# A change to a kernel

A Trainium2 kernel in raw Bass. Each change is traced through the code before it is run; then its result is given, and at the end why.

## The inputs

From the reference program:

~~~python
kernel_name = 'mk_decoder_postln_d2_seqx_r4_89a94b'
~~~

The reference program's inputs, by name, type and shape:

~~~text
x: float32 [8, 256, 512]
ctx_2048: float32 [8, 256, 512]
L0_attn_w_qkv: float32 [1536, 512]
L0_attn_w_out: float32 [512, 512]
L0_xattn_Wq: float32 [512, 512]
L0_xattn_bq: float32 [512]
L0_xattn_Wkv: float32 [512, 1024]
L0_xattn_bkv: float32 [1024]
L0_xattn_Wp: float32 [512, 512]
L0_xattn_bp: float32 [512]
L0_ffn_W0: float32 [2048, 512]
L0_ffn_bias0: float32 [2048]
L0_ffn_W1: float32 [512, 2048]
L0_ffn_bias1: float32 [512]
L1_attn_W_in: float32 [512, 1024]
L1_attn_conv_w: float32 [512, 512, 4]
L1_attn_conv_b: float32 [512]
L1_attn_W_x: float32 [512, 160]
L1_attn_W_dt: float32 [128, 512]
L1_attn_b_dt: float32 [512]
L1_attn_A_log: float32 [512, 16]
L1_attn_D: float32 [512]
L1_attn_W_out: float32 [512, 512]
L1_xattn_Wq: float32 [512, 512]
L1_xattn_Wg: float32 [512, 512]
L1_xattn_bg: float32 [512]
L1_xattn_Wkv: float32 [1024, 512]
L1_xattn_Wo: float32 [512, 512]
L1_ffn_gate: float32 [8, 512]
L1_ffn_expert_bias: float32 [8]
L1_ffn_w1: float32 [8, 256, 512]
L1_ffn_w2: float32 [8, 512, 256]
L1_ffn_w3: float32 [8, 256, 512]
L1_ffn_shared_w1: float32 [256, 512]
L1_ffn_shared_w2: float32 [512, 256]
L1_ffn_shared_w3: float32 [256, 512]
~~~

## The kernel

This version passes the check below. Parts that the changes do not touch are left out, as marked.

~~~python
from contextlib import ExitStack
import concourse.bass as bass
from concourse import mybir
F32 = mybir.dt.float32
F16 = mybir.dt.float16
BF16 = mybir.dt.bfloat16
F32R = mybir.dt.float32r
I32 = mybir.dt.int32
I16 = mybir.dt.int16
U8 = mybir.dt.uint8
ALU = mybir.AluOpType
ACT = mybir.ActivationFunctionType
AX = mybir.AxisListType
P = 128
B, S, D = 8, 256, 512
T = B * S
TT = T // P
TB = S // P
KD = D // P
H, HD = 16, 32
HQ = P // HD
EPS = 1e-5
SCALE = 1.0 / float(HD) ** 0.5
ROUND = 12582912.0
LN255 = 5.541263545158426
# ... lines 26 to 31 stand in the diff
    def __call__(self, ins):
        self.n += 1
        ins.then_inc(self.sem, 1)
        self.eng.wait_ge(self.sem, ONE + self.turn * self.per + self.n)
# ... lines 36 to 39 left out
        ins = v.bn_stats(ln.stats[:, t, :], y[:, t, :])
# ... lines 41 to 43 left out
def normalise_seen(v, chain, y, out, ln, n):
    for t in range(TB):
        ins = v.bn_aggr(ln.moments[:, t, :], ln.stats[:, t, :])
    chain(ins)
    v.tensor_scalar(ln.shifted[:, :], ln.moments[:, :, 1], EPS, None, ALU.add).then_inc(ln.shifted_ready, 1)
    v.wait_ge(ln.rstd_ready, ONE + n + 1)
    for t in range(TB):
        ins = v.tensor_scalar(out[:, t, :], y[:, t, :], ln.moments[:, t, 0:1], ln.rstd[:, t:t + 1],
                              ALU.subtract, ALU.mult)
    return ins
def inverse_root(g, ln, n):
    g.wait_ge(ln.shifted_ready, ONE + n + 1)
    g.tensor_tensor(ln.rstd[:, :], ln.shifted[:, :], ln.minus_half[:, :], ALU.pow).then_inc(ln.rstd_ready, 1)
# ... lines 57 to 59 left out
        self.moments = p.sb("moments", [P, TB, 2])
        self.shifted = p.sb("shifted", [P, TB])
        self.rstd = p.sb("rstd", [P, TB])
# ... lines 63 to 67 left out
def flat(a):
    return a.rearrange("p a b -> p (a b)")
# ... lines 70 to 78 left out
def to_features(pe, dst, w, at, xT, tiles=KD):
# ... lines 80 to 84 left out
def to_tokens(pe, dst, xT, w, at=0, width=D, tiles=KD, first=True, last=True):
# ... lines 86 to 92 left out
def inverse_roots(g, ln, count=B):
# ... lines 94 to 106 left out
def both_stored(stored, count):
    def wait(eng):
        for s in (0, 1):
            eng.wait_ge(stored[s], ONE + 16 * count)
# ... lines 111 to 122 left out
    def sb(self, name, shape, dt=F32):
        return self.stack.enter_context(self.nc.sbuf_tensor(f"{self.name}_{name}", shape, dt, side=self.side))
    def sb_scratch(self, name, shape, dt=F32):
        return self.scratch.enter_context(self.nc.sbuf_tensor(f"{self.name}_{name}", shape, dt, side=self.side))
    def ps(self, name, shape, dt=F32):
        return self.stack.enter_context(self.nc.psum_tensor(f"{self.name}_{name}", shape, dt))
    def sem(self, name, start=ONE):
        self.sems.append(self.nc.alloc_semaphore(name=f"{self.name}_{name}"))
        if start:
            self.nc.gpsimd.sem_inc(self.sems[-1], start)
        return self.sems[-1]
# ... lines 134 to 139 left out
        for sem in self.sems:
# ... lines 141 to 143 left out
def tokens(dram, b):
    return dram.rearrange("(b t p) d -> p b t d", p=P, t=TB)[:, bass.ds(b, 1), :, :].rearrange("p b t d -> p (b t) d")
# ... lines 146 to 150 left out
def self_attention(nc, A, x_in, x_out, hold):
    K, V, Y, Q = range(4)
    TURNS = 3 * KD + TB
    with Phase(nc, "sa", "left") as p:
        y_out = p.sb("y_out", [P, TB, D])
        y = p.sb("y", [P, TB, D])
        ln = Norm(p)
        consts = p.sem("consts"); mask_loaded = p.sem("mask_loaded"); w_loaded = [p.sem(f"w_{name}_loaded") for name in "qkv"]; wo_loaded = p.sem("wo_loaded")
        x_loaded = p.sem("x_loaded"); res_loaded = p.sem("res_loaded"); stored = p.sem("stored")
        wide_full = [p.sem(f"wide_full{i}") for i in (0, 1)]; wide_free = [p.sem(f"wide_free{i}") for i in (0, 1)]
        sc_ps = p.sem("sc_ps"); sc_read = p.sem("sc_read")
        neg_ready = p.sem("neg_ready"); prob_ready = p.sem("prob_ready"); normed = p.sem("normed")
# ... lines 163 to 169 stand in the diff
            v.wait_ge(ln.stats_seen, ONE + 2 * n)
            v.sem_inc(v_waited, 1)
            for t in range(TB):
                ins = v.bn_aggr(ln.moments[:, t, :], ln.stats[:, t, :])
            ins.then_inc(chain_y, 1)
            v.wait_ge(chain_y, ONE + n)
            v.tensor_scalar(ln.shifted[:, :], ln.moments[:, :, 1], EPS, None, ALU.add).then_inc(ln.shifted_ready, 1)
            v.wait_ge(ln.rstd_ready, ONE + n)
            v.wait_ge(stored, ONE + 16 * (n - 1))
            for t in range(TB):
                ins = v.tensor_scalar(y_out[:, t, :], y[:, t, :], ln.moments[:, t, 0:1], ln.rstd[:, t:t + 1],
# ... lines 181 to 187 left out
        def late_sync(sp):
            sp.wait_ge(y_done, ONE + B)
            sp.dma_start(tokens(x_out, B - 1), y_out[:, :, :]).then_inc(stored, 16)
# ... lines 191 to 194 left out
        ident = p.sb("ident", [P, P])
# ... lines 196 to 202 left out
        prob = [p.sb(f"prob{j}", [P, HQ, 3 * P]) for j in range(KD)]
        probT = [p.sb(f"probT{i}", [P, HQ, P]) for i in range(3)]
        top = p.sb("top", [P, HQ, 2])
        neg = [p.sb(f"neg{s}", [P, HQ, 2]) for s in (0, 1)]
# ... lines 207 to 214 stand in the diff
        tp = p.ps("tp", [P, HQ, P])
        block = p.block()
        def run(eng, step):
# ... lines 218 to 241 left out
        def _(sp):
            sp.dma_start(ident[:, :], A["ident"]).then_inc(consts, 16)
            sp.dma_start(x[:, :, :], tokens(x_in, 0)).then_inc(x_loaded, 16)
# ... lines 245 to 248 left out
            def step(n, s, post, back, after, later):
                if post:
                    sp.wait_ge(y_done, ONE + n - 1)
                    sp.dma_start(y[:, :, :], tokens(x_in, n - 1)).then_inc(res_loaded, 16)
                if later and not (isinstance(n, int) and n + 3 >= B):
                    sp.wait_ge(tp_ps, ONE + turn(n, 1, 3) + 1)
                    sp.dma_start(x[:, :, :], tokens(x_in, n + 3)).then_inc(x_loaded, 16)
                if post and not (isinstance(n, int) and n == B):
                    sp.wait_ge(y_done, ONE + n)
                    sp.dma_start(tokens(x_out, n - 1), y_out[:, :, :]).then_inc(stored, 16)
                if isinstance(n, int) and n == B - 3:
                    ahead.fetch_values(sp)
                if isinstance(n, int) and n == B - 2:
                    ahead.fetch(sp)
                    sp.wait_ge(stored, ONE + 32)
                    ahead.fetch_inputs(sp)
            run(sp, step)
# ... lines 266 to 282 stand in the diff
            def step(n, s, post, back, after, later):
                def scores(n, s, j):
                    pe.wait_ge(sc_read, ONE + n * KD + j)
                    if j == 0:
                        pe.wait_ge(wide_free[1], ONE + uses(n - 1, K) + 1)
                    for at, q_at, k_at, width in ((0, 0, 0, P), (P, P, 0, S)):
                        for r in range(HQ):
                            rows = slice(r * HD, (r + 1) * HD)
                            ins = pe.matmul(sc[:, r, at:at + width], q[s][rows, j, q_at:q_at + P],
                                            k[s][rows, j, k_at:k_at + width], start=True, stop=True,
                                            tile_position=(r * HD, 0))
                    ins.then_inc(sc_ps, 1)
                def turned(j, i, src):
                    pe.wait_ge(tp_sb, ONE + turn(n, j, i))
                    for r in range(HQ):
                        ins = pe.transpose(tp[:, r, :], src(r), ident[:, :])
# ... lines 299 to 303 left out
                def values(j):
# ... lines 305 to 308 left out
                    for to, t, part, start, stop in ((0, 0, 0, True, True), (1, 0, 1, True, False), (1, 1, 2, False, True)):
                        for r in range(HQ):
                            rows = slice(r * HD, (r + 1) * HD)
# ... lines 312 to 351 left out
                for j, use in enumerate((K, V, Y, Q)):
# ... lines 353 to 375 left out
                    if j < TB:
                        if later:
                            if j == 0:
                                pe.wait_ge(x_loaded, ONE + 16 * (n + 3))
# ... lines 380 to 386 left out
        def _(act):
# ... lines 388 to 397 left out
            def step(n, s, post, back, after, later):
                def keep(use, i):
# ... lines 400 to 405 left out
                    act.activation(out, src, ACT.Copy).then_inc(wide_free[i], 1)
# ... lines 407 to 415 left out
                for j, use in enumerate((K, V, Y, Q)):
# ... lines 417 to 428 left out
                    if back:
# ... lines 430 to 432 left out
                        act.activation(oT[s][:, j, :], oT_psum[:, :], ACT.Copy).then_inc(oT_sb, 1)
# ... lines 434 to 508 left out
def cross_projections(nc, A, x_in, keep):
    MOVES = 1 + TB * H // 8
    with Phase(nc, "xp", "right") as p:
# ... lines 512 to 522 left out
        x_loaded = [p.sem(f"x_loaded{s}") for s in (0, 1)]
# ... lines 524 to 533 left out
        def fetch(sp):
            sp.dma_start(keep.ident[:, :], A["ident"]).then_inc(consts, 16)
# ... lines 536 to 538 left out
        def fetch_values(sp):
            sp.dma_start(b_v[:, :], A["L0_xattn_bkv"][D:2 * D].rearrange("(k p) -> p k", p=P),
                         allow_slow_non_contiguous=True).then_inc(b_v_loaded, 16)
# ... lines 542 to 544 left out
        def load_x(sp, n, s):
            sp.dma_start(x[s][:, :, :], tokens(x_in, n)).then_inc(x_loaded[s], 16)
        def load_c(sp, n, s):
            sp.dma_start(cT[s][:, :, :], tiled(A["ctxT"])[:, :, bass.ds(n * S, S)]).then_inc(c_loaded[s], 16)
# ... lines 549 to 607 left out
        def _(pe):
# ... lines 609 to 632 left out
            def step(n, s, has_move):
# ... lines 634 to 642 left out
                pe.wait_ge(x_loaded[s], ONE + (n - s) * 8 + 16)
# ... lines 644 to 671 left out
            for i in range(B):
# ... lines 673 to 676 left out
                for t in range(TB):
                    for m in range(KD):
                        at = (i * TB + t) * P
# ... lines 680 to 683 left out
        def _(act):
            act.wait_ge(consts, ONE + 48)
            act.activation(keep.ident_b[:, :], keep.ident[:, :], ACT.Copy).then_inc(ident_b_ready, 1)
# ... lines 687 to 699 left out
            def step(n, s, has_move):
# ... lines 701 to 705 left out
                act.activation(flat(xT[:, :, :]), flat(wide[0][:, :, :]), ACT.Copy).then_inc(xT_sb, 1)
# ... lines 707 to 717 left out
        def _(v):
# ... lines 719 to 721 left out
            def step(n, s, has_move):
# ... lines 723 to 741 left out
                into, at = (vT[0], n * S) if static else (vT[1], (n - B // 2) * S)
# ... lines 743 to 758 left out
            def quarter(i, m):
                at = i % 2 * 2 * S
# ... lines 761 to 801 left out
def cross_heads(nc, keep):
    with Phase(nc, "xh", "left") as p:
# ... lines 804 to 812 left out
        waited = p.sem("waited"); v_ready = p.sem("v_ready")
        loaded = [p.sem(f"loaded{s}") for s in range(SLOTS)]; sp_waited = p.sem("sp_waited")
        def load(sp, h, s):
            for a in range(3):
                rows = slice(a * HD, (a + 1) * HD)
# ... lines 818 to 878 left out
        def _(pe):
# ... lines 880 to 884 left out
            def score_to_see(h, s, t, k, fresh=False):
                out, at, n = look(t, k)
# ... lines 887 to 1020 left out
def cross_output(nc, A, x_in, x_out, keep):
    with Phase(nc, "xo", "right") as p:
        y_out = [p.sb(f"y_out{s}", [P, TB, D]) for s in (0, 1)]
        ln = Norm(p)
# ... lines 1025 to 1029 left out
        x_loaded = [p.sem(f"x_loaded{s}") for s in (0, 1)]
        stored = [p.sem(f"stored{s}") for s in (0, 1)]
# ... lines 1032 to 1161 left out
def gelu_ffn(nc, A, x_in, x_out, hold):
# ... lines 1163 to 1166 left out
    with Phase(nc, "gf", "left") as p:
        hold.conv_at = (nc.sbuf_base + 31) // 32 * 32
        w0 = [p.sb(f"w0_{i}", [P, KD, F], F32R) for i in (0, 1)]
        w1 = [[p.sb(f"w1_first{i}", [P, KF // 2, D], F32R) for i in (0, 1)]]
        y_out = p.sb("y_out", [P, 2, TB, D])
        ln = Norm(p)
        b0 = p.sb("b0", [P, KF])
        b1 = p.sb("b1", [P, D])
        ident = p.sb("ident", [P, P])
        x = [p.sb("x0", [P, TB, D])]
        whole = [p.sb_scratch(f"whole{i}", [P, CHUNK]) for i in (0, 1)]
# ... lines 1178 to 1181 left out
        x_loaded = [p.sem(f"x_loaded{s}") for s in (0, 1)]
        x_free = [p.sem(f"x_free{s}") for s in (0, 1)]
        stored = [p.sem(f"stored{s}") for s in (0, 1)]
        xT_ps = p.sem("xT_ps"); xT_half = p.sem("xT_half"); xT_sb = p.sem("xT_sb")
        hid_ps = p.sem("hid_ps"); hid_half = p.sem("hid_half"); hid_sb = p.sem("hid_sb")
        y_ps = p.sem("y_ps"); y_read = p.sem("y_read"); y_done = p.sem("y_done"); chain_v = p.sem("chain_v")
        chunks = [(A["W0T"], c) for c in range(KD)] + [(A["W1T"], c) for c in range(KD)]
# ... lines 1189 to 1192 left out
        def fetch(sp):
            sp.dma_start(ident[:, :], A["ident"]).then_inc(consts, 16)
            sp.dma_start(b1[:, :], over_partitions(A["L0_ffn_bias1"], D)).then_inc(consts, 16)
            sp.dma_start(b0[:, :], A["L0_ffn_bias0"].rearrange("(k p) -> p k", p=P),
                         allow_slow_non_contiguous=True).then_inc(consts, 16)
# ... lines 1198 to 1220 left out
        p.fetch, p.fetch_inputs, p.fetch_chunk, p.chunks = fetch, fetch_inputs, fetch_chunk, len(chunks)
# ... lines 1222 to 1241 left out
        p.sb("unused", [P, TB, D], F16)
# ... lines 1243 to 1387 left out
SUMMED = P + HQ
def state_space(nc, A, x_in, x_out, hold):
# ... lines 1390 to 1400 left out
    with Phase(nc, "ss", "right") as p:
# ... lines 1402 to 1404 left out
        ln = Norm(p)
        w_x = p.sb("w_x", [P, KD, DT + 2 * N])
        ident = p.sb("ident", [P, P])
# ... lines 1408 to 1415 left out
        x_loaded = p.sem("x_loaded"); res_loaded = p.sem("res_loaded"); stored = p.sem("stored")
# ... lines 1417 to 1424 left out
        def fetch(sp):
            sp.dma_start(ident[:, :], A["ident"]).then_inc(consts, 16)
            sp.dma_start(w_in[:, :, :], tiled(A["L1_attn_W_in"])).then_inc(w_loaded, 16)
            for tile, name in ((b_conv, "L1_attn_conv_b"), (b_dt, "L1_attn_b_dt"), (skip, "L1_attn_D")):
                sp.dma_start(tile[:, :], A[name].rearrange("(k p) -> p k", p=P),
                             allow_slow_non_contiguous=True).then_inc(consts, 16)
# ... lines 1431 to 1469 left out
        xs = [p.sb(f"xs{s}", [P, KD, S]) for s in (0, 1)]
# ... lines 1471 to 1482 left out
        hold.kv = [flat(a[:, :, :])[:, 0:KD * SUMMED] for a in (delta[0], du[0])]
# ... lines 1484 to 1508 left out
        def place(s, j):
# ... lines 1510 to 1568 left out
        def _(pe):
            pe.wait_ge(consts, ONE + 80)
            pe.wait_ge(w_loaded, ONE + 16)
            def step(q, s, post, back, mid, front):
# ... lines 1573 to 1616 left out
                def piece(k):
# ... lines 1618 to 1729 left out
                    else:
                        if front:
                            wait_read(pe, q, s, XC1)
                            if static and n == -2:
                                pe.wait_ge(padded, ONE + 1)
# ... lines 1735 to 1763 left out
                def results(t):
# ... lines 1765 to 1811 left out
        def _(act):
            act.wait_ge(consts, ONE + 80)
            act.activation(flat(a[:, :, :]), flat(a[:, :, :]), ACT.Exp).then_inc(a_exp, 1)
            def step(q, s, post, back, mid, front):
                n = q * 2 + s
                static = isinstance(q, int)
                def decays(q, s, k):
                    c = chunk_of(q, s, k)
                    if k == 0:
                        act.wait_ge(delta_ready, ONE + q * 2 + s + 1)
                        if isinstance(q, int) and q * 2 + s == 0:
                            act.wait_ge(a_ready, ONE + 1)
                            act.wait_ge(padded, ONE + 1)
# ... lines 1825 to 1836 left out
                def copy(out, src, j):
                    act.activation(out, src, ACT.Copy).then_inc(freed[place(s, j)], 1)
# ... lines 1839 to 1843 left out
                def early_keep(b, j, last_j):
                    at = (KD - 1) * SUMMED
                    copy(hold.kv[b][:, 0:at], wait_filled(act, q, s, j)[:, 0:at], j)
                    copy(hold.kv[b][:, at:], wait_filled(act, q, s, last_j)[:, 0:SUMMED], last_j)
                def early_features(t, j):
                    src = wait_filled(act, q, s, j)
                    act.activation(early_exp[:, t, :], src[:, :], ACT.Relu, scale=-1.0)
                    act.activation(early_relu[:, t, :], src[:, :], ACT.Relu).then_inc(freed[place(s, j)], 1)
                    wait_read(act, q, s, j)
                    act.activation(early_exp[:, t, :], early_exp[:, t, :], ACT.Exp, scale=-1.0).then_inc(keys_ready, 1)
                for k in range(N):
                    if k == 2 and mid:
# ... lines 1856 to 1861 left out
                        convolved(src, (0, 1)).then_inc(freed[place(1 - s, CONV_A)], 1)
                    if k == 6:
                        if mid:
                            convolved(wait_filled(act, q, s, CONV_B), (2, 3)).then_inc(freed[place(s, CONV_B)], 1)
# ... lines 1866 to 1909 left out
                    if k == 10 and mid:
                        for i in (0, 1):
# ... lines 1912 to 1918 left out
                            ins.then_inc(freed[place(s, Z + i)], 1)
                        wait_read(act, q, s, Z + 1)
                        act.activation(flat(soft[:, :, :]), flat(soft[:, :, :]), ACT.Exp, scale=-1.0).then_inc(exp_z, 1)
                        act.wait_ge(exp_z, ONE + n + 2)
                        act.activation(flat(soft[:, :, :]), flat(soft[:, :, :]), ACT.Ln, bias=1.0).then_inc(ln_z, 1)
# ... lines 1924 to 1940 left out
                    if k == 14 and mid:
                        for t in range(TB):
                            src = wait_filled(act, q, s, GATE + t)
                            act.activation(gate[1 - s][:, t, :], src[:, :], ACT.Silu).then_inc(freed[place(s, GATE + t)], 1)
# ... lines 1945 to 1993 left out
        def _(v):
# ... lines 1995 to 1999 left out
            ins.then_inc(padded, 1)
            v.wait_ge(a_exp, ONE + 1)
            v.tensor_scalar(flat(a[:, :, :]), flat(a[:, :, :]), -1.0, None, ALU.mult).then_inc(a_ready, 1)
            def step(q, s, post, back, mid, front):
                n = q * 2 + s
                static = isinstance(q, int)
                def scan(k):
# ... lines 2007 to 2009 left out
                    v.tensor_tensor_scan(flat(state[k % RING][:, :, :]), flat(decay[k % RING][:, :, :]),
                                         flat(state[k % RING][:, :, :]), 0.0, ALU.mult, ALU.add).then_inc(scanned, 1)
# ... lines 2012 to 2021 left out
                for k in range(N):
# ... lines 2023 to 2029 left out
                    if k in (8, 10) and post:
# ... lines 2031 to 2034 left out
                        v.tensor_tensor(y[:, t, :], src[:, :], y[:, t, :], ALU.add).then_inc(freed[place(s, j)], 1)
# ... lines 2036 to 2050 left out
def linear_attention(nc, A, x_in, x_out, hold):
    SMALL = 1e-6
    with Phase(nc, "la", "left") as p:
        assert (nc.sbuf_base + 31) // 32 * 32 == hold.conv_at
        p.sb("under_w_conv", [P, KD * KD * D])
        ln = Norm(p)
        ident = p.sb("ident", [P, P])
        mask = p.sb("mask", [P, SUMMED])
        consts = p.sem("consts"); w_loaded = p.sem("w_loaded"); kv_loaded = p.sem("kv_loaded"); ones_set = p.sem("ones_set")
        x_loaded = [p.sem(f"x_loaded{s}") for s in (0, 1)]
        c_loaded = [p.sem(f"c_loaded{s}") for s in (0, 1)]
        x_free = [p.sem(f"x_free{s}") for s in (0, 1)]
        stored = [p.sem(f"stored{s}") for s in (0, 1)]
# ... lines 2064 to 2068 left out
        oT_ps = p.sem("oT_ps"); oT_sb = p.sem("oT_sb"); y_ps = p.sem("y_ps"); y_read = p.sem("y_read"); y_done = p.sem("y_done")
# ... lines 2070 to 2079 left out
        def load_c(sp, n, s):
            sp.dma_start(cT[s][:, :, :], tiled(A["ctxT"])[:, :, bass.ds(n * S, S)]).then_inc(c_loaded[s], 16)
        def load_x(sp, n, s):
            sp.dma_start(x[s][:, :, :], tokens(x_in, n)).then_inc(x_loaded[s], 16)
        def fetch(sp):
            sp.dma_start(ident[:, :], A["ident"]).then_inc(consts, 16)
# ... lines 2086 to 2094 left out
        def late_vector(v):
            last = Chain(v, chain_y, 3, B - 1)
            last.n = 1
            normalise(v, last, y, y_out[1], ln, B - 1).then_inc(y_done, 1)
# ... lines 2099 to 2101 left out
        def late_sync(sp):
            sp.wait_ge(y_done, ONE + B)
            sp.dma_start(tokens(x_out, B - 1), y_out[1][:, :, :]).then_inc(stored[1], 16)
# ... lines 2105 to 2110 left out
        y_out = [p.sb(f"y_out{s}", [P, TB, D]) for s in (0, 1)]
# ... lines 2112 to 2134 left out
        def _(sp):
# ... lines 2136 to 2150 left out
            for n in range(B - 1):
# ... lines 2152 to 2154 left out
                if n == B - 2:
                    ahead.fetch(sp)
                    for s in (0, 1):
                        sp.wait_ge(stored[s], ONE + 16)
                    ahead.fetch_inputs(sp)
                sp.wait_ge(y_done, ONE + n + 1)
                sp.dma_start(tokens(x_out, n), y_out[n % 2][:, :, :]).then_inc(stored[n % 2], 16)
# ... lines 2162 to 2168 left out
        def _(pe):
            pe.wait_ge(consts, ONE + 64)
            pe.wait_ge(ones_set, ONE + 1)
            def step(n, s, has_y, back, keys):
                if keys:
# ... lines 2174 to 2177 left out
                    to_tokens(pe, w[1], cT[s], w_kv, at=D).then_inc(v_ps, 1)
                if isinstance(n, int) and n == 0:
                    pe.wait_ge(w_loaded, ONE + 48)
                if has_y:
                    pe.wait_ge(o_sb, ONE + n)
                    transpose_tokens(pe, as_features(w[2]), o, ident).then_inc(oT_ps, 1)
                if back:
                    pe.wait_ge(x_loaded[s], ONE + (n - s) * 8 + 16)
# ... lines 2186 to 2188 left out
                    transpose_tokens(pe, as_features(w[0]), x[s], ident).then_inc(xT_ps, 1)
                if has_y:
                    pe.wait_ge(oT_sb, ONE + n)
                    to_tokens(pe, w[2], oT, w_o).then_inc(y_ps, 1)
# ... lines 2193 to 2218 left out
        def _(act):
            def step(n, s, has_y, back, keys):
                if keys:
# ... lines 2222 to 2224 left out
                    act.activation(val[:, :, 0:P], flat(w[1][:, :, :]).rearrange("p (k d) -> p k d", d=P),
                                   ACT.Copy).then_inc(v_sb, 1)
                if has_y:
                    act.wait_ge(oT_ps, ONE + n)
                    act.activation(flat(oT[:, :, :]), flat(w[2][:, :, :]), ACT.Copy).then_inc(oT_sb, 1)
                if back:
                    act.wait_ge(xT_ps, ONE + n + 1)
                    act.activation(flat(xT[:, :, :]), flat(w[0][:, :, :]), ACT.Copy).then_inc(xT_sb, 1)
# ... lines 2233 to 2235 left out
                    act.activation(flat(g[:, :, :]), flat(g[:, :, :]), ACT.Tanh, scale=0.5).then_inc(g_sb, 1)
# ... lines 2237 to 2239 left out
        def _(v):
# ... lines 2241 to 2243 left out
            def step(n, s, has_y, back, keys):
                chain = Chain(v, chain_v, 3, n)
                def feature_map(turn, at, ps_ready, src, dst, ready):
                    v.wait_ge(ps_ready, ONE + at + 1)
                    v.tensor_scalar(low[:, :], flat(src[:, :, :]), 0.0, None, ALU.min).then_inc(low_ready, 1)
# ... lines 2249 to 2251 left out
                    v.wait_ge(ready, ONE + at + 1)
                if keys:
                    feature_map(n * 2 - EARLY, n - EARLY, k_ps, w[0], k, k_sb)
                if has_y:
                    last = Chain(v, chain_y, 3, n - 1)
                    v.wait_ge(y_ps, ONE + n)
# ... lines 2258 to 2260 left out
                    v.wait_ge(stored[1 - s], ONE + (n - 1 - (1 - s)) * 8)
                    if back:
                        normalise(v, last, y, y_out[1 - s], ln, n - 1).then_inc(y_done, 1)
                        last.end()
                if back:
# ... lines 2266 to 2290 left out
                                          each_head(by_heads[:, :, KD - 1, :], TB), ALU.mult))
                    v.wait_ge(g_sb, ONE + n + 1)
                    v.scalar_tensor_tensor(flat(o[:, :, :]), flat(g[:, :, :]), 1.0, flat(o[:, :, :]),
# ... lines 2294 to 2300 stand in the diff
    REGION = T
# ... lines 2302 to 2308 stand in the diff
    U32 = mybir.dt.uint32
    with Phase(nc, "ex", "right") as p:
        ln = Norm(p)
        w1 = p.sb("w1", [P, E * KD, HID], BF16)
        w3 = p.sb("w3", [P, E * KD, HID], BF16)
        w2 = p.sb("w2", [P, E * KH, D], BF16)
# ... lines 2315 to 2317 left out
        router = p.sb("router", [P, KD, E])
        bias = p.sb("bias", [P, E])
        order = p.sb("order", [P, E])
        ident = p.sb("ident", [P, P])
        below = p.sb("below", [P, P])
# ... lines 2323 to 2338 stand in the diff
            sp.dma_start(x[n % SLOTS_X][:, :, :], tokens(x_in, n)).then_inc(x_loaded[n % SLOTS_X], 16)
        def fetch_experts(g):
            for tile, name in ((w1, "w1T"), (w3, "w3T"), (w2, "w2T")):
                g.dma_start(tile[:, :, :], tiled(A[name])).then_inc(e_loaded, 16)
        def fetch(sp):
            sp.dma_start(ident[:, :], A["ident"]).then_inc(consts, 16)
            sp.dma_start(order[:, :], A["order"]).then_inc(consts, 16)
            sp.dma_start(bias[:, :], over_partitions(A["L1_ffn_expert_bias"], E)).then_inc(consts, 16)
# ... lines 2347 to 2355 left out
        x += [p.sb(f"x{s}", [P, TB, D]) for s in range(2, SLOTS_X)]
# ... lines 2357 to 2359 left out
        one = p.sb("one", [P, E])
        base = p.sb("base", [P, E])
        numbers = p.sb("numbers", [P, BLOCKS])
        score = [p.sb(f"score{s}", [P, TB, E]) for s in (0, 1)]
        left = p.sb("left", [P, TB, E])
        same = p.sb("same", [P, TB, E])
        best = p.sb("best", [P, TB])
        pick = p.sb("pick", [P, B, 2, TB, E])
        both = p.sb("both", [P, B, TB, E], BF16)
        before = p.sb("before", [P, TT + 1, E], BF16)
        rank = p.sb("rank", [P, TB, E])
        part = p.sb("part", [P, 2, TB, E])
# ... lines 2372 to 2379 stand in the diff
        past = p.sb("past", [P, BLOCKS, E])
        expert = p.sb("expert", [P, BLOCKS])
        skipped = p.sb("skipped", [P, BLOCKS])
        digits = p.sb("digits", [P, WORDS, PER_WORD])
        powers = p.sb("powers", [P, WORDS, PER_WORD])
        word = p.sb("word", [P, WORDS])
        rows_at = p.sb("rows_at", [P, BLOCKS], I32)
        experts_at = p.sb("experts_at", [P, WORDS], I32)
# ... lines 2388 to 2402 stand in the diff
        xin = [p.ps(f"xin{i}", [P, D]) for i in range(TB)]
        logits, counts = y_psum[:, 0, 0:TB * E], y_psum[:, 0, 0:E]
# ... lines 2405 to 2411 stand in the diff
        @block.sync
        def _(sp):
            behind.late_sync(sp)
            behind.finish(sp)
            for n in range(2, B):
                if n >= SLOTS_X:
                    sp.wait_ge(xT_ps, ONE + n - SLOTS_X + 1)
                    sp.wait_ge(xs_ready, ONE + n - SLOTS_X + 1)
                load_x(sp, n)
            sp.wait_ge(tab_ready, ONE + 1)
            def load_rows(j):
# ... lines 2423 to 2473 stand in the diff
            g.wait_ge(e_loaded, 48)
        @block.tensor
        def _(pe):
            pe.wait_ge(consts, ONE + 80)
            def turn_input(n):
                pe.wait_ge(x_loaded[n % SLOTS_X], ONE + 16 * (n // SLOTS_X + 1))
                pe.wait_ge(xT_sb, ONE + n)
                for t, bank in enumerate(xin):
                    for c in range(KD):
                        ins = pe.transpose(bank[:, c * P:(c + 1) * P], x[n % SLOTS_X][:, t, c * P:(c + 1) * P], ident[:, :])
                ins.then_inc(xT_ps, 1)
            def route(n):
                pe.wait_ge(xT_sb, ONE + n + 1)
                pe.wait_ge(r_exp, ONE + n)
                for t in range(TB):
                    for c in range(KD):
                        ins = pe.matmul(logits[:, t * E:(t + 1) * E], xT[n][:, c, t * P:(t + 1) * P],
                                        router[:, c, :], start=(c == 0), stop=(c == KD - 1))
                ins.then_inc(r_ps, 1)
            def count_earlier(n):
# ... lines 2494 to 2498 left out
                for t in range(TB):
                    out = ranks[n == B - 1][:, t * E:(t + 1) * E]
# ... lines 2501 to 2508 left out
            def load_experts():
                pe.wait_ge(tab_ready, ONE + 1)
                return [pe.value_load(experts_at[0:1, i:i + 1], min_val=0, max_val=E ** PER_WORD - 1) for i in range(WORDS)]
# ... lines 2512 to 2518 stand in the diff
                        .rearrange("p e k n -> p (e k) n")
                    ins = to_features(pe, dst, by_expert, 0, rowT[j % 4], KH)
                ins.then_inc(up_ps, 1)
            def contract(j, e):
# ... lines 2523 to 2525 left out
                by_expert = w2[:, :, :].rearrange("p (e k) n -> p e k n", e=E)[:, bass.ds(e, 1), :, :]\
# ... lines 2527 to 2532 left out
            def add_shared(n):
                if n == 0:
                    pe.wait_ge(oe_ready, ONE + BLOCKS)
                elif n < PAIRS:
                    pe.wait_ge(hid_ready, ONE + B + BLOCKS)
                else:
                    pe.wait_ge(y_done, ONE + n - PAIRS + 1)
                for t in range(TB):
                    out = sums[n % PAIRS][t]
                    for c in range(KD):
                        pe.matmul(out[:, c * P:(c + 1) * P], xT[n][:, c, t * P:(t + 1) * P], ident[:, :],
                                  is_transpose=True, start=(c == 0), stop=False, skip_group_check=True)
                    for k in range(KH):
# ... lines 2546 to 2552 stand in the diff
                                        stop=(i == 1), skip_group_check=True)
                ins.then_inc(y_ps, 1)
            for n in (0, 1):
# ... lines 2556 to 2590 left out
            for n in range(B):
                add_results(n)
                if n >= 1 and n + PAIRS - 1 < B:
                    add_shared(n + PAIRS - 1)
        @block.scalar
        def _(act):
            act.wait_ge(consts, ONE + 80)
            def front(n):
                act.wait_ge(xT_ps, ONE + n + 1)
                for t, bank in enumerate(xin):
                    ins = act.activation(xT[n][:, :, t * P:(t + 1) * P], bank[:, :].rearrange("p (a c) -> p a c", c=P),
                                         ACT.Copy)
                ins.then_inc(xT_sb, 1)
            def odds(n):
                act.wait_ge(r_ps, ONE + n + 1)
                if n >= 2:
                    act.wait_ge(placed, ONE + n - 1)
                act.activation(flat(score[n % 2][:, :, :]), logits, ACT.Exp, scale=-1.0).then_inc(r_exp, 1)
# ... lines 2609 to 2618 stand in the diff
                act.wait_ge(up_ps, ONE + n + 1)
                if n >= 2:
                    act.wait_ge(hid_ready, ONE + n - 1)
                act.activation(flat(shared1[n % 2][:, :, :]), flat(up1[n % 2][:, :, :]), ACT.Silu).then_inc(act_ready, 1)
            def gate(j):
# ... lines 2624 to 2626 left out
                act.activation(flat(act1[j % 2][:, :, :]), flat(up1[j % 2][:, :, :]), ACT.Silu).then_inc(act_ready, 1)
# ... lines 2628 to 2650 left out
        def _(v):
# ... lines 2652 to 2662 left out
            v.tensor_scalar(base[:, :], order[:, :], -float(REGION), float(E * REGION), ALU.mult, ALU.add).then_inc(made, 1)
# ... lines 2664 to 2731 left out
            def take(j):
                v.wait_ge(down, ONE + j + 1)
                if j >= 3:
                    v.wait_ge(oe_sent[j % 3], 16 * TB * (j // 3))
                v.tensor_copy(oe[j % 3][:, :, :], y_psum[:, :, :]).then_inc(oe_ready, 1)
            def normal(n):
                chain = Chain(v, chain_y, 2, n)
                v.wait_ge(y_ps, ONE + n + 1)
                for t in range(TB):
                    ins = v.bn_stats(ln.stats[:, t, :], sums[n % PAIRS][t])
                chain(ins)
                for t in range(TB):
# ... lines 2744 to 2754 stand in the diff
            choose(0)
            behind.late_vector(v)
            choose(1)
            multiply_shared(0)
# ... lines 2759 to 2772 left out
            for j in range(BLOCKS):
# ... lines 2774 to 2776 left out
            take(BLOCKS - 1)
            for n in range(B):
                normal(n)
def decoder(nc, A, out):
    keep, hold = Phase(nc, "xa", "right"), Phase(nc, "hold", "right")
    keep.ident = keep.sb("ident", [P, P])
    keep.ident_b = keep.sb("ident_b", [P, P], BF16)
    keep.q_scale = keep.sb("q_scale", [P, TT, H])
    keep.v_scale = keep.sb("v_scale", [P, KD])
    keep.qT = nc.dram_tensor("xa_qT", [D, T], BF16, kind="Internal").ap()
    keep.kT = nc.dram_tensor("xa_kT", [H, 3 * HD, T], BF16, kind="Internal").ap()
# ... lines 2788 to 2799 stand in the diff
            phases[i - 2].zero()
        if i == 4:
            keep.close()
# ... lines 2803 to 2808 left out
    hold.close()
    nc.all_engine_barrier()
    for p in phases[-2:] + [hold]:
# ... lines 2812 to 2837 left out
        "order": np.tile(np.arange(8, 0, -1, dtype=np.float32), (P, 1)),
# ... lines 2839 to 2841 left out
def kernel(**inputs):
# ... lines 2843 to 2847 left out
    A = {k[3:]: nc.dram_tensor(k, a.shape, mybir.dt.from_np(a.dtype), kind="ExternalInput").ap()
# ... lines 2849 to 2851 left out
    result = run_bass_kernel_spmd(nc, [arrays], core_ids=[0])
    return result.results[0]["out"].reshape(B, S, D)
~~~

## The check

Each version is built for the chip and then run in the instruction-level simulator with its race detector on. The run must end, and the outputs must be finite and agree with the reference within bounds. A version can fail by a data race, a semaphore race, a deadlock, NaN or inf, wrong values, a read of memory that it has not written, or a refusal by the build. The simulator fills memory that was never written with NaN and refuses most reads of bytes that still belong to an earlier tile.

## Change 1, to the kernel above

~~~diff
--- before.py
+++ after.py
@@ -26,6 +26,8 @@
 NEG = -1e30
 ONE = 1
 EXPERT_ROWS = (8 + 1) * T
+UNUSED = 8
+ROW = 512 + 32
 class Chain:
     def __init__(self, eng, sem, per=0, turn=0):
         self.eng, self.sem, self.per, self.turn, self.n = eng, sem, per, turn, 0
@@ -163,7 +165,7 @@
         tp_ps = p.sem("tp_ps"); tp_sb = p.sem("tp_sb")
         oT_ps = p.sem("oT_ps"); oT_sb = p.sem("oT_sb"); y_done = p.sem("y_done")
         chain_s = p.sem("chain_s"); chain_n = p.sem("chain_n"); chain_y = p.sem("chain_y"); v_waited = p.sem("v_waited")
-        zeros_set = p.sem("zeros_set")
+        unused_set = p.sem("unused_set")
         def finish(eng):
             eng.wait_ge(stored, ONE + 16 * B)
         def shifted(v, n):
@@ -207,8 +209,7 @@
         total = [p.sb(f"total{s}", [P, HQ, 2]) for s in (0, 1)]
         inv = p.sb("inv", [P, HQ, 2])
         oT = [p.sb(f"oT{s}", [P, KD, S]) for s in (0, 1)]
-        zeros = p.sb("zeros", [P, 4096], BF16)
-        unused = p.sb("unused", [P, EXPERT_ROWS // P], mybir.dt.int32)
+        unused = p.sb("unused", [P, UNUSED, ROW], BF16)
         oT_psum = p.ps("oT_psum", [P, S])
         wide = [p.ps(f"wide{i}", [P, D]) for i in (0, 1)]
         sc = p.ps("sc", [P, HQ, D])
@@ -266,17 +267,18 @@
         @block.gpsimd
         def _(g):
             g.memset(ln.minus_half[:, :], -0.5).then_inc(ln.half_set, 1)
-            g.memset(zeros[:, :], 0.0).then_inc(zeros_set, 1)
-            g.iota(unused[:, :], [[1, unused.shape[-1]]], base=2 * T, channel_multiplier=unused.shape[-1]).then_inc(zeros_set, 1)
+            g.memset(unused[:, :, :], 0.0).then_inc(unused_set, 1)
             g.wait_ge(ln.half_set, ONE + 1)
-            g.wait_ge(zeros_set, ONE + 2)
-            g.dma_start(hold.names_in.rearrange("(p r) o -> p (r o)", p=P), unused[:, :].bitcast(hold.names_in.dtype)).then_inc(hold.zeroed, 16)
-            chunks = hold.rows_in.rearrange("(p r) d -> p (r d)", p=P).rearrange("p (c n) -> p c n", n=zeros.shape[-1])
+            g.wait_ge(unused_set, ONE + 1)
+            g.iota(unused[:, :, D:D + 2].bitcast(mybir.dt.int32)[:, :, 0], [[1, UNUSED]], base=2 * T, channel_multiplier=UNUSED)\
+                .then_inc(unused_set, 1)
+            g.wait_ge(unused_set, ONE + 2)
+            chunks = hold.rows_in.rearrange("(p r) d -> p (r d)", p=P).rearrange("p (c n) -> p c n", n=UNUSED * ROW)
             for n in range(B - 1):
                 inverse_root(g, ln, n)
                 for c in range(3 * n, min(3 * n + 3, chunks.shape[1])):
-                    g.dma_start(chunks[:, c, :], zeros[:, :]).then_inc(hold.zeroed, 16)
-            g.wait_ge(hold.zeroed, 16 * (chunks.shape[1] + 1))
+                    g.dma_start(chunks[:, c, :], flat(unused[:, :, :])).then_inc(hold.zeroed, 16)
+            g.wait_ge(hold.zeroed, 16 * chunks.shape[1])
         @block.tensor
         def _(pe):
             pe.wait_ge(consts, ONE + 16)
@@ -2294,7 +2296,7 @@
                                            ALU.add, ALU.mult).then_inc(o_sb, 1)
                     chain.end()
             steps(v, step)
-def experts(nc, A, x_in, x_out, rows_in, names_in):
+def experts(nc, A, x_in, x_out, rows_in):
     E = 8
     HID = 256
     KH = HID // P
@@ -2302,7 +2304,7 @@
     BLOCKS = 2 * T // S + E - 1
     SLOTS_X = 5
     PAIRS = 4
-    NAMES = 4
+    NAME = slice(D, D + 2)
     PER_WORD = 8
     WORDS = -(-BLOCKS // PER_WORD)
     I32 = mybir.dt.int32
@@ -2323,16 +2325,16 @@
         x = [p.sb(f"x{s}", [P, TB, D]) for s in (0, 1)]
         consts = p.sem("consts"); s_loaded = p.sem("s_loaded"); e_loaded = p.sem("e_loaded", start=0)
         x_loaded = [p.sem(f"x_loaded{s}") for s in range(SLOTS_X)]
-        stored = [p.sem(f"stored{s}") for s in (0, 1)]
+        stored = p.sem("stored")
         made = p.sem("made"); xT_ps = p.sem("xT_ps"); xT_sb = p.sem("xT_sb"); r_ps = p.sem("r_ps"); r_exp = p.sem("r_exp")
         chosen = p.sem("chosen"); cum_ps = p.sem("cum_ps"); placed = p.sem("placed"); xs_ready = p.sem("xs_ready")
         scattered = [p.sem(f"scattered{s}", start=0) for s in (0, 1)]
         count_ps = p.sem("count_ps"); tab_ready = p.sem("tab_ready")
-        row_loaded = [p.sem(f"row_loaded{i}") for i in range(4)]
+        block_loaded = [p.sem(f"block_loaded{i}") for i in range(4)]
         up_ps = p.sem("up_ps"); act_ready = p.sem("act_ready"); hid_ready = p.sem("hid_ready"); down = p.sem("down")
-        name_loaded = [p.sem(f"name_loaded{i}") for i in range(NAMES)]; named = p.sem("named")
+        padded = p.sem("padded"); named = p.sem("named")
         oe_ready = p.sem("oe_ready"); oe_sent = [p.sem(f"oe_sent{i}", start=0) for i in range(3)]
-        got = [p.sem(f"got{i}") for i in range(PAIRS)]
+        got = [p.sem(f"got{n}") for n in range(B)]
         y_ps = p.sem("y_ps"); y_done = p.sem("y_done")
         chain_c = p.sem("chain_c"); chain_r = p.sem("chain_r"); chain_p = p.sem("chain_p"); chain_t = p.sem("chain_t"); chain_y = p.sem("chain_y")
         def load_x(sp, n):
@@ -2372,8 +2374,7 @@
         weight = [p.sb(f"weight{s}", [P, 2, TB]) for s in (0, 1)]
         place_f = p.sb("place_f", [P, B, 2, TB])
         place = p.sb("place", [P, B, 2, TB], U32)
-        names = p.sb("names", [P, B, 2, TB], U32)
-        name = [p.sb(f"name{i}", [P, TB], U32) for i in range(NAMES)]
+        name = p.sb("name", [P, BLOCKS, TB, 2], BF16)
         blocks = p.sb("blocks", [P, E])
         blocks_i = p.sb("blocks_i", [P, E], I32)
         ends = p.sb("ends", [P, E])
@@ -2388,15 +2389,16 @@
         xT = [p.sb(f"xT{n}", [P, KD, S]) for n in range(B)]
         shared1 = [p.sb(f"shared1_{i}", [P, KH, S]) for i in (0, 1)]
         shared = [p.sb(f"shared{n}", [P, KH, S]) for n in range(B)]
-        xs = [p.sb(f"xs{s}", [P, 2, TB, D], BF16) for s in (0, 1)]
+        xs = [p.sb(f"xs{s}", [P, 2, TB, ROW], BF16) for s in (0, 1)]
         rowT = [p.sb(f"rowT{i}", [P, KD, S], BF16) for i in range(4)]
         act1 = [p.sb(f"act1_{i}", [P, KH, S], BF16) for i in (0, 1)]
         hid = [p.sb(f"hid{i}", [P, KH, S], BF16) for i in (0, 1)]
         oe = [p.sb(f"oe{i}", [P, TB, D], BF16) for i in range(3)]
         result = [flat(t[:, :, :]).bitcast(BF16).rearrange("p (t n) -> p t n", t=TB) for t in x]
-        result += [t[:, :, :, :].rearrange("p i t d -> p (i t d)").rearrange("p (t n) -> p t n", t=TB) for t in xs]
+        result += [t[:, :, :, :].rearrange("p i t d -> p (i t d)")[:, 0:2 * TB * D].rearrange("p (t n) -> p t n", t=TB)
+                   for t in xs]
         result.append(p.sb("result7", [P, TB, 2 * D], BF16)[:, :, :])
-        y_out = [p.sb(f"y_out{s}", [P, TB, D]) for s in (0, 1)]
+        y_out = [t.rearrange("p t n -> p (t n)").bitcast(ident.dtype).rearrange("p (t d) -> p t d", t=TB) for t in result]
         y_psum = p.ps("y_psum", [P, TB, D])
         up1 = [p.ps(f"up1_{i}", [P, KH, S]) for i in (0, 1)]
         up3 = [p.ps(f"up3_{i}", [P, KH, S]) for i in (0, 1)]
@@ -2405,7 +2407,7 @@
         ranks = [y_psum[:, 1, 0:TB * E], xin[1][:, 0:TB * E]]
         sums = [[y_psum[:, 0, :], y_psum[:, 1, :]]] + [[flat(u[i][:, :, :]) for i in (0, 1)] for u in (up1, up3)]
         sums.append([bank[:, :] for bank in xin])
-        results = nc.dram_tensor("ex_results", [2 * T + (E + 1) * REGION, D], BF16, kind="Internal").ap()
+        results = nc.dram_tensor("ex_results", [2 * T + UNUSED * P, D], BF16, kind="Internal").ap()
         block = p.block()
         def block_rows(dram, at):
             return dram[bass.ds(at, S), :].rearrange("(t p) d -> p t d", p=P)
@@ -2423,51 +2425,50 @@
                 at = sp.value_load(rows_at[0:1, j:j + 1], min_val=0, max_val=EXPERT_ROWS - S)
                 if j == 0:
                     for s in (0, 1):
-                        sp.wait_ge(scattered[s], 16 * 4 * TB * B // 2)
+                        sp.wait_ge(scattered[s], 16 * 2 * TB * B // 2)
                 if j >= 4:
                     sp.wait_ge(up_ps, ONE + B + j - 3)
-                sp.dma_start_transpose(rowT[j % 4][:, :, :], rows_in[bass.ds(at, S), :]).then_inc(row_loaded[j % 4], 16)
-                if j >= NAMES:
-                    sp.wait_ge(oe_sent[(j - NAMES) % 3], 16 * TB * ((j - NAMES) // 3 + 1))
-                sp.dma_start(name[j % NAMES][:, :], names_in[bass.ds(at, S), :].rearrange("(t p) o -> p (t o)", p=P),
-                             allow_slow_non_contiguous=True).then_inc(name_loaded[j % NAMES], 16)
+                rows = rows_in[bass.ds(at, S), :]
+                sp.dma_start(name[:, j, :, :], rows[:, NAME].rearrange("(t p) o -> p t o", p=P),
+                             allow_slow_non_contiguous=True).then_inc(block_loaded[j % 4], 16)
+                sp.dma_start_transpose(rowT[j % 4][:, :, :], rows[:, 0:D]).then_inc(block_loaded[j % 4], 16)
             for j in range(BLOCKS):
                 load_rows(j)
             for i in range(3):
                 sp.wait_ge(oe_sent[i], 16 * TB * ((BLOCKS - 1 - i) // 3 + 1))
             for n in range(B):
-                if n >= PAIRS:
-                    sp.wait_ge(y_ps, ONE + n - PAIRS + 1)
                 sp.dma_start(result[n], results[n * 2 * S:(n + 1) * 2 * S, :]
-                             .rearrange("(t p c) d -> p t (c d)", p=P, c=2)).then_inc(got[n % PAIRS], 16)
+                             .rearrange("(t p c) d -> p t (c d)", p=P, c=2)).then_inc(got[n], 16)
             for n in range(B):
                 sp.wait_ge(y_done, ONE + n + 1)
-                sp.dma_start(tokens(x_out, n), y_out[n % 2][:, :, :]).then_inc(stored[n % 2], 16)
-            for s in (0, 1):
-                sp.wait_ge(stored[s], ONE + 16 * (B // 2))
+                sp.dma_start(tokens(x_out, n), y_out[n][:, :, :]).then_inc(stored, 16)
+            sp.wait_ge(stored, ONE + 16 * B)
         @block.gpsimd
         def _(g):
             behind.late_pool(g)
             g.memset(ln.minus_half[:, :], -0.5).then_inc(ln.half_set, 1)
-            g.iota(names[:, :, :, :].bitcast(I32), [[2 * S, B], [1, 2], [2 * P, TB]], base=0, channel_multiplier=2).then_inc(named, 1)
+            g.wait_ge(x_loaded[2], ONE + 16)
+            for s in (0, 1):
+                g.memset(xs[s][:, :, :, D:ROW], 0.0).then_inc(padded, 1)
             g.wait_ge(ln.half_set, ONE + 1)
-            g.wait_ge(named, ONE + 1)
+            g.wait_ge(padded, ONE + 2)
             for n in range(B):
+                if n >= 2:
+                    g.wait_ge(scattered[n % 2], 16 * 2 * TB * (n // 2))
+                g.iota(xs[n % 2][:, :, :, NAME].bitcast(I32)[:, :, :, 0], [[1, 2], [2 * P, TB]], base=2 * S * n,
+                       channel_multiplier=2).then_inc(named, 1)
+                g.wait_ge(named, ONE + n + 1)
                 g.wait_ge(placed, ONE + n + 1)
                 g.wait_ge(xs_ready, ONE + n + 1)
                 for i in (0, 1):
                     for t in range(TB):
                         g.indirect_dma_start(rows_in, bass.IndirectOffsetOnAxis(ap=place[:, n, i, t:t + 1], axis=0),
                                              xs[n % 2][:, i, t, :], None).then_inc(scattered[n % 2], 16)
-                for i in (0, 1):
-                    for t in range(TB):
-                        g.indirect_dma_start(names_in, bass.IndirectOffsetOnAxis(ap=place[:, n, i, t:t + 1], axis=0),
-                                             names[:, n, i, t:t + 1], None).then_inc(scattered[n % 2], 16)
             for j in range(BLOCKS):
-                g.wait_ge(name_loaded[j % NAMES], ONE + 16 * (j // NAMES + 1))
+                g.wait_ge(block_loaded[j % 4], ONE + 32 * (j // 4 + 1))
                 g.wait_ge(oe_ready, ONE + j + 1)
                 for t in range(TB):
-                    g.indirect_dma_start(results, bass.IndirectOffsetOnAxis(ap=name[j % NAMES][:, t:t + 1], axis=0),
+                    g.indirect_dma_start(results, bass.IndirectOffsetOnAxis(ap=name[:, j, t, :].bitcast(U32), axis=0),
                                          oe[j % 3][:, t, :], None).then_inc(oe_sent[j % 3], 16)
             for n in range(B):
                 inverse_root(g, ln, n)
@@ -2512,7 +2513,7 @@
             def expert(j):
                 return pe.snap((words[j // PER_WORD] >> (3 * (j % PER_WORD))) & (E - 1), min_val=0, max_val=E - 1)
             def expand(j, e):
-                pe.wait_ge(row_loaded[j % 4], ONE + 16 * (j // 4 + 1))
+                pe.wait_ge(block_loaded[j % 4], ONE + 32 * (j // 4 + 1))
                 pe.wait_ge(hid_ready, ONE + B + j - 1)
                 for dst, w in ((up1[j % 2], w1), (up3[j % 2], w3)):
                     by_expert = w[:, :, :].rearrange("p (e k) n -> p e k n", e=E)[:, bass.ds(e, 1), :, :]\
@@ -2546,7 +2547,7 @@
                         pe.matmul(out, shared[n][:, k, t * P:(t + 1) * P], s2[:, k, :], start=False, stop=False,
                                   skip_group_check=True)
             def add_results(n):
-                pe.wait_ge(got[n % PAIRS], ONE + 16 * (n // PAIRS + 1))
+                pe.wait_ge(got[n], ONE + 16)
                 for t in range(TB):
                     for i in (0, 1):
                         ins = pe.matmul(sums[n % PAIRS][t], ident_b[:, :], result[n][:, t, i * D:(i + 1) * D], start=False,
@@ -2609,10 +2610,10 @@
             def scale(n):
                 act.wait_ge(placed, ONE + n + 1)
                 if n >= 2:
-                    act.wait_ge(scattered[n % 2], 16 * 4 * TB * (n // 2))
+                    act.wait_ge(scattered[n % 2], 16 * 2 * TB * (n // 2))
                 for i in (0, 1):
                     for t in range(TB):
-                        ins = act.activation(xs[n % 2][:, i, t, :], x[n % SLOTS_X][:, t, :], ACT.Copy,
+                        ins = act.activation(xs[n % 2][:, i, t, 0:D], x[n % SLOTS_X][:, t, :], ACT.Copy,
                                              scale=weight[n % 2][:, i, t:t + 1])
                 ins.then_inc(xs_ready, 1)
             def gate_shared(n):
@@ -2744,11 +2745,9 @@
                     ins = v.bn_aggr(ln.moments[:, t, :], ln.stats[:, t, :])
                 chain(ins)
                 v.tensor_scalar(ln.shifted[:, :], ln.moments[:, :, 1], EPS, None, ALU.add).then_inc(ln.shifted_ready, 1)
-                if n >= 2:
-                    v.wait_ge(stored[n % 2], ONE + 16 * (n // 2))
                 v.wait_ge(ln.rstd_ready, ONE + n + 1)
                 for t in range(TB):
-                    ins = v.tensor_scalar(y_out[n % 2][:, t, :], sums[n % PAIRS][t], ln.moments[:, t, 0:1], ln.rstd[:, t:t + 1],
+                    ins = v.tensor_scalar(y_out[n][:, t, :], sums[n % PAIRS][t], ln.moments[:, t, 0:1], ln.rstd[:, t:t + 1],
                                           ALU.subtract, ALU.mult)
                 ins.then_inc(y_done, 1)
                 chain.end()
@@ -2788,12 +2787,11 @@
     after = [nc.dram_tensor(f"x_after_{name}", [T, D], F32, kind="Internal").ap()
              for name in ("self_attention", "cross_attention", "gelu_ffn", "state_space", "linear_attention")]
     hold.zeroed = hold.sem("zeroed", start=0)
-    hold.rows_in = nc.dram_tensor("ex_rows_in", [EXPERT_ROWS, D], BF16, kind="Internal").ap()
-    hold.names_in = nc.dram_tensor("ex_names_in", [EXPERT_ROWS, 1], mybir.dt.uint32, kind="Internal").ap()
+    hold.rows_in = nc.dram_tensor("ex_rows_in", [EXPERT_ROWS, ROW], BF16, kind="Internal").ap()
     stages = [self_attention(nc, A, A["x"], after[0], hold), cross_projections(nc, A, after[0], keep), cross_heads(nc, keep),
               cross_output(nc, A, after[0], after[1], keep), gelu_ffn(nc, A, after[1], after[2], hold),
               state_space(nc, A, after[2], after[3], hold), linear_attention(nc, A, after[3], after[4], hold),
-              experts(nc, A, after[4], out, hold.rows_in, hold.names_in)]
+              experts(nc, A, after[4], out, hold.rows_in)]
     phases = [next(stages[0])]
     for i, stage in enumerate(stages):
         if i >= 2:
~~~

### Trace

1. Hunks in order.
 - Constants `UNUSED = 8` and `ROW = 544` appear.
 - `self_attention`: `zeros` and the old `unused` become one bf16 `unused[P, 8, 544]`; `zeros_set` becomes `unused_set`; the fill of `hold.rows_in` takes whole rows, names included.
 - `experts`: `names_in`, `names`, `NAMES` and `name_loaded` go. `row_loaded` becomes `block_loaded`; `padded` is added; `stored` is single; `got` has 8.
 - `name` is `[P, 23, TB, 2]` bf16; `xs` has 544 columns; `y_out` aliases `result`; `results` has 4096 + 1024 rows.
 - SP, Pool, PE, ACT and Vector loops follow, then the DRAM declarations.

2. Fill geometry. `rows_in` has 18432 rows, so 144 rows per partition, 78336 elements. Divided by `UNUSED * ROW` = 4352 this gives 18 chunks exactly. The loop `range(3 * n, min(3 * n + 3, 18))` issues 0..2 at n=0, 15..17 at n=5 and nothing at n=6. The final wait `16 * chunks.shape[1]` = 288 equals 18 increments of 16. `zeroed` starts at 0, so the sum is met.

3. Ordering of the fill tile. The memset raises `unused_set` to 2, `g.wait_ge(unused_set, ONE + 1)` precedes the iota, and `ONE + 2` precedes the first DMA. The overlapping Pool writes are therefore ordered by semaphore. The iota view: columns 512..513 of bf16 start at byte 1024 and rows step 1088 bytes, both multiples of 4; after the bitcast it is `[P, 8]` int32, and the pattern has 8 values. Legal for Pool in SBUF. The tile is 8704 bytes against 8192 + 576 before, so it shrinks.

4. Name values. An unused row gets 4096 + 8p + r, at most 4096 + 1016 + 7 = 5119; `results` has 5120 rows. In bounds. A real row gets 512n + 2p + i + 256t from `[[1, 2], [2 * P, TB]]`, `base=2 * S * n`; the maximum is 3584 + 254 + 1 + 256 = 4095. The read-back `(t p c) d` with c=2 picks row 512n + 256t + 2p + c, the same mapping.

5. Are scatter indices still unique? The 18 chunks share the same 1024 names, and 128 consecutive padding rows hold only few distinct ones: rows 0 and 8 of one partition's share both carry 4096 + 8p. There are 23 × 256 = 5888 block rows for 4096 real ones, so 1792 padding rows are scattered and collisions are certain, both within one indirect DMA and between the DMAs of t=0 and t=1. The Trainium skill's DMA page warns that in a scatter with a repeated index one writer's data remains. The values do not matter here: padding rows are zero on input, give zero output, and rows from 4096 up are never read, since `result[n]` reads below 4096. What stays open is whether the detector counts two scatters that hit the same dump row as a race. Nothing printed orders the DMA of t=0 against that of t=1. The earlier names were distinct, so the passing version does not show how it is judged.

6. `xs` on Pool. `g.wait_ge(x_loaded[2], ONE + 16)` comes before the two memsets of `D:ROW`. SP issues that load only after `behind.finish(sp)`, so bytes of the preceding phase are finished with. `padded` reaches 3, and `ONE + 2` = 3 is waited on before the first iota. For n=0 and 1 no `scattered` wait is needed. At n=2 the wait is 16·2·2·1 = 64, and n=0 issued four scatters, 64. At n=7 it is 192, from n=1, 3, 5. Then `named` at `ONE + n + 1`, `placed` and `xs_ready` precede the scatters. Columns 514..543 were zeroed once and are not overwritten before the scatters have read them, so all 544 source columns are written.

7. ACT `scale(n)` writes `0:D` while Pool writes columns from 512 up: disjoint bytes. Its wait is also 64·(n//2), consistent. SP at j=0 waits for 16·2·2·4 = 256 on each `scattered[s]`, the sum of four n of each parity.

8. `block_loaded`. Each j adds 32 from two DMAs on slot j%4. PE and Pool wait for 1 + 32(j//4 + 1), which is met only when both have landed. At j=4 SP first waits `up_ps` ≥ 1 + 8 + 1, meaning `expand(0)` ran, which itself had waited for 33. So no increment of j=4 can fill j=0's count. At j=22 the wait is up_ps ≥ 1+8+19, `expand(18)`; slot 2 then stands at 161 and goes to 193 = 1 + 32·6. No partial-count hazard.

9. `name` has one place per j, so dropping the `oe_sent` wait in `load_rows` frees nothing too early. `name[:, j, t, :]` is 4 bytes at offset 4(2j + t), aligned for U32, shape `[P, 1]`. The names are written through an int32 view, copied as bytes, and read as U32. As bf16 halves the patterns are below 0x1400 and 0, never NaN.

10. The transpose reads `rows[:, 0:D]`: 2-byte data, 256 rows, pitch 1088 bytes (34 × 32), destination SBUF. The skill's transpose limits (2-byte dtype, multiple of 16, SBUF destination, HWDGE queue) hold. All transposes come from SP, so there is one stream. A strided DRAM source is not forbidden there.

11. Results and `y_out`. There are five `x`, two `xs` and one `result7`: eight slots. An `xs` slot is 2176 elements flat, cut to 2048, then viewed as 1024 fp32, `[P, 2, 512]`. `result[5]` lands on `xs[0]`, including padding columns; those writers were waited on by Pool before the scatters, and SP waited for `scattered`. The `x[n]` slots had their readers ahead of the expert phase, and SP has passed all `oe_sent` waits. Dropping the `y_ps` wait for n ≥ 4 is safe because `got[n]` is no longer shared.

12. `normal(n)` writes `y_out[n]` over `result[n]`. PE reads `result[n]` after `got[n]` ≥ 17 and its last matmul raises `y_ps`; Vector waits for `y_ps` ≥ n + 2 first. The store waits for `y_done`. Nothing else writes slot n, so the removed `stored` wait has no remaining purpose. The final `ONE + 16 * B` = 129 counts eight stores.

13. Space: `xs` adds 512 bytes in all, `name` is 184, and `y_out` frees 8192. Net smaller. Lines that allocate between the two phases are left out, but shifts are a few hundred bytes.

14. Weighing. All counts, bounds and alias orders close. The riskiest new access is the Vector write of `y_out[n]` on `result[n]`, closed by `v.wait_ge(y_ps, ONE + n + 1)`. The one thing not closed is the repeated dump rows: harmless in value, yet reportable as a race if scattered addresses are compared. The forecast is a pass, with a data race as the main alternative.

Verdict before the run: it passes the check (chance of passing: 64 in 100).

### Result

The version failed with a data race.

~~~text
RaceCondition: Single-core race (core 0)
WRITE(ex_results) without proper synchronization with prior op WRITE(ex_results) that updates ex_oe_sent1 to 16, but this WRITE only waited on ex_oe_sent1 >= 0 since its last clear or decrement (9 increments before that are not counted). Both are SDMA packets (numbered per (queue, engine) ring, over the whole run, in the order their producers registered them): prior is packet #55 on SWDGE queue 0 (qPoolDynamic) engine 14; current is packets on SWDGE queue 0 (qPoolDynamic) engines 0,2,4,6 (#56 on engine 0): one is a single packet on engine 14 and the other is sprayed over several engines, of wh [cut]
Prior Instruction I-29474 :  PL DMACopy out=[dt.bfloat16@ex_results_set:[[512, 5120], [1, 512]]] in=[dt.bfloat16@ex_oe1_set:[[1024, 128], [1, 512]], dt.uint32@ex_name_set+2:[[46, 128], [1, 1]], R[Pool_last_index_29472]] queue=qPoolDynamic mode=Copy oob_is_err=True cce_op=AluOpType.bypass single_packet=False ant_dge_precooked=False  update:S[ex_oe_sent1]+=16
Current Instruction I-29477 :  PL DMACopy out=[dt.bfloat16@ex_results_set:[[512, 5120], [1, 512]]] in=[dt.bfloat16@ex_oe1_set+512:[[1024, 128], [1, 512]], dt.uint32@ex_name_set+3:[[46, 128], [1, 1]], R[Pool_last_index_29475]] queue=qPoolDynamic mode=Copy oob_is_err=True cce_op=AluOpType.bypass single_packet=False ant_dge_precooked=False  update:S[ex_oe_sent1]+=16
~~~

## Trying a fix

Step 5 found it. Offsets `ex_name_set+2` and `+3` are block 1's t=0 and t=1, the two scatters on `ex_oe_sent1`; their shared padding names start at 4096. Other blocks can repeat them too. Every padding row therefore needs its own dump row.

~~~diff
--- before.py
+++ after.py
@@ -271,11 +271,13 @@
             g.wait_ge(ln.half_set, ONE + 1)
             g.wait_ge(unused_set, ONE + 1)
-            g.iota(unused[:, :, D:D + 2].bitcast(mybir.dt.int32)[:, :, 0], [[1, UNUSED]], base=2 * T, channel_multiplier=UNUSED)\
-                .then_inc(unused_set, 1)
-            g.wait_ge(unused_set, ONE + 2)
             chunks = hold.rows_in.rearrange("(p r) d -> p (r d)", p=P).rearrange("p (c n) -> p c n", n=UNUSED * ROW)
             for n in range(B - 1):
                 inverse_root(g, ln, n)
                 for c in range(3 * n, min(3 * n + 3, chunks.shape[1])):
+                    if c > 0:
+                        g.wait_ge(hold.zeroed, 16 * c)
+                    g.iota(unused[:, :, D:D + 2].bitcast(mybir.dt.int32)[:, :, 0], [[1, UNUSED]], base=2 * T + UNUSED * c,
+                           channel_multiplier=EXPERT_ROWS // P).then_inc(unused_set, 1)
+                    g.wait_ge(unused_set, ONE + 2 + c)
                     g.dma_start(chunks[:, c, :], flat(unused[:, :, :])).then_inc(hold.zeroed, 16)
             g.wait_ge(hold.zeroed, 16 * chunks.shape[1])
@@ -2408,5 +2410,5 @@
         sums = [[y_psum[:, 0, :], y_psum[:, 1, :]]] + [[flat(u[i][:, :, :]) for i in (0, 1)] for u in (up1, up3)]
         sums.append([bank[:, :] for bank in xin])
-        results = nc.dram_tensor("ex_results", [2 * T + UNUSED * P, D], BF16, kind="Internal").ap()
+        results = nc.dram_tensor("ex_results", [2 * T + EXPERT_ROWS, D], BF16, kind="Internal").ap()
         block = p.block()
         def block_rows(dram, at):
~~~

Row 144p + 8c + r now carries 4096 plus its own index, at most 22527 against 22528 result rows, so no two scatters share a dump row. Each iota waits for the previous chunk's DMA and each DMA for its iota; the counts end at 288 and 20. On-chip space is unchanged. The risks are a hidden fault in the `result` and `y_out` aliases, and the longer Pool stream. Chance of passing: 82 in 100.

The patched version passed the check.

The run confirms that distinct dump rows remove the race and that the `result` and `y_out` aliases pass; the patched version was not run on a chip. The patch cures the overlap. It gives up the smaller `results` and the overlap of the fill DMAs. "Every padding row therefore needs its own dump row" is too strong: blocks three apart are ordered through `take`, and rows outside the blocks are never scattered. The message does not show which padding names block 1's two scatters shared; 4096 is only where the dump range starts. That no two scatters share a dump row also rests on each block having rows of its own, and the lines that compute `rows_at` are left out.

## Why change 1 failed

The message reports two scatters of block 1 into `ex_results` with nothing ordering them. It prints no row numbers, but real rows have distinct names, so only dump rows can meet. That both would write zeros there did not excuse them. Before the change, an iota over the whole partition and the larger `results` kept all destinations distinct.

Only the checker objects: `result[n]` reads rows below 4096, and the Trainium skill's DMA page says that a repeated scatter index within one DMA leaves one writer's data. No chip run shows it.

The trace in hindsight. Step 5 had the cause but left the point open, and step 14 called it "harmless in value" and ranked it below a pass. The assumption was that an unread destination might be excused. The stated check fails any data race.

The printed code gave a further sign. The removed iota used `channel_multiplier=unused.shape[-1]`, 144 names per partition, and `results` had `2 * T + (E + 1) * REGION` rows. Step 5 noted that the old names were distinct but took this as no evidence. It was the very thing that protected the same scatter loop in the passing kernel.

Other counts hold on recount: 18 chunks, 64 per `scattered` round, 193 on `block_loaded`, 184 bytes for `name`. No second fault showed when the patched version ran.

To carry over. When a change shrinks a dump region or reuses one tile of scatter indices, count the distinct destinations against the rows scattered. If two unordered scatters can meet on one row, forecast a race even when nobody reads that row.
